# A change to a kernel

A Trainium2 kernel in Tile for eight cores. Each change is traced through the code before it is run; then its result is given, and at the end why.

## The inputs

From the reference program:

~~~python
kernel_name = 'mk_sandwich_d1_jaxref_r4_96e569'
~~~

The reference program's inputs, by name, type and shape, before any split over the cores:

~~~text
L0_attn_hidden_states: bfloat16 [16, 512, 512]
L0_attn_Wq: bfloat16 [512, 512]
L0_attn_bq: bfloat16 [512]
L0_attn_Wk: bfloat16 [512, 512]
L0_attn_bk: bfloat16 [512]
L0_attn_Wv: bfloat16 [512, 512]
L0_attn_bv: bfloat16 [512]
L0_attn_Wo: bfloat16 [512, 512]
L0_attn_bo: bfloat16 [512]
L0_ffn_gate_w: bfloat16 [1408, 512]
L0_ffn_up_w: bfloat16 [1408, 512]
L0_ffn_down_w: bfloat16 [512, 1408]
L0_ffn_gate_s: bfloat16 [1408]
L0_ffn_up_s: bfloat16 [1408]
L0_ffn_down_s: bfloat16 [512]
~~~

## The kernel

This version passes the check below.

~~~python
import numpy as np
import ml_dtypes
import concourse.bass as bass
from concourse import mybir
from concourse.libnrt import PhysicalAddress, get_dma_mask_from_physical
from concourse.replica_groups import logical_to_physical_core_id
BF = mybir.dt.bfloat16
F32 = mybir.dt.float32
ACT = mybir.ActivationFunctionType
OP = mybir.AluOpType
P = 128
EPS = 1e-5
def input_shard_spec():
    eight = ("core_a", "core_b", "hbm")
    return {
        "L0_attn_hidden_states": (eight, None, None),
        "L0_attn_Wo": (eight, None),
        "L0_ffn_gate_w": ("core_a", ("core_b", "hbm")),
        "L0_ffn_up_w": ("core_a", ("core_b", "hbm")),
        "L0_ffn_gate_s": ("core_a",),
        "L0_ffn_up_s": ("core_a",),
        "L0_ffn_down_w": (eight, None),
        "L0_ffn_down_s": (eight,),
    }
def rope_tables():
    dim, T = 16, 512
    theta = 10000.0 ** (-np.arange(0, dim, 2, dtype=np.float64) / dim)
    t = np.arange(T)
    temporal = np.floor((t // 144) * 0.5)
    ang = (t + temporal)[None, :] * theta[:, None]
    p = np.arange(P)
    half, head, x = p // 16 % 2, p // 8 % 2, p % 8
    source = p // 32 * 32 + head * 16 + half * 8 + x
    perm, rot = np.zeros((P, P)), np.zeros((P, P))
    perm[source, p] = 1.0
    rot[p, p // 32 * 32 + (p + 16) % 32] = np.where(half == 0, -1.0, 1.0)
    sin = np.sin(ang)[x]
    return [np.eye(P), rot.T, perm, np.stack([head == 0, head == 1], axis=1), np.cos(ang)[x], sin, np.where(half == 0, -1.0, 1.0)[:, None] * sin]
INF = float("inf")
TICK, PHASE = 3413.3, 1770.0
PEONLY = []
SAFE = 1e15
NP = ()
class Plan:
    def __init__(self):
        self.t = {"pe": 0.0, "act": 0.0, "dve": 0.0, "pool": 0.0}
        self.now, self.cols = 0.0, {}
        self.ready = {}
        self.freed = {}
        self.size = {}
        self.count = {}
    def warm(self, k):
        return self.cols.get(k - 1, 0) >= 3060
    def run(self, eng, ns, *deps, weight=None):
        if eng == "pe":
            t = self.st = max(self.t["pe"], self.now)
            weight = 1.0 if weight is None else weight / ns
            while ns > 0.5:
                k = int((t + PHASE) // TICK)
                rate = (1.95 if self.warm(k - 1) else 2.4) if self.warm(k) else 1.2
                n = min(ns, ((k + 1) * TICK - PHASE - t) * rate + 0.01)
                self.cols[k] = self.cols.get(k, 0) + n * weight
                ns -= n
                t += n / rate
            self.t["pe"] = t
            return t + 100
        self.t[eng] = max([self.t[eng], *deps]) + ns
        return self.t[eng] + 100
    def restart(self):
        for e in self.t:
            self.t[e] = 0.0
        self.now = 0.0
        self.cols.clear()
        for name, size in self.size.items():
            self.ring(name, size)
    def ring(self, name, size):
        self.size[name], self.count[name], self.freed[name] = size, 0, {}
    def avail(self, name, n=1):
        k = self.count[name] + n - 1 - self.size[name]
        return 0.0 if k < 0 else max(self.freed[name].get(j, INF) for j in range(max(0, k - n + 1), k + 1))
    def take(self, name):
        self.count[name] += 1
        return self.count[name] - 1
    def free(self, name, k, t):
        self.freed[name][k] = t
    def at(self, *keys):
        return max(self.ready.get(k, INF) for k in keys)
def trace_streams(plan, streams, idle):
    live = []
    for g in streams:
        r = next(g, None)
        if r is not None:
            live.append([g, r])
    while live:
        best, best_t = None, INF
        now = plan.t["pe"]
        for s in live:
            when, ring = s[1]
            t = when()
            for r in ring:
                t = max(t, plan.avail(r))
            t = max(t, now)
            if ring is NP and t <= now + 60:
                best, best_t = s, t
                break
            if t < best_t and not best_t <= now + 60:
                best, best_t = s, t
        assert best is not None, "no stream can go on"
        if best_t > now + 350 and idle(now, best_t):
            continue
        plan.now = best_t
        r = next(best[0], None)
        if r is None:
            live.remove(best)
        else:
            best[1] = r
def kernel(tc, ins, outs):
    nc = tc.nc
    bf = ml_dtypes.bfloat16
    x_in = ins["L0_attn_hidden_states"]
    out = outs[0]
    consts = np.concatenate(rope_tables(), axis=1).astype(bf)
    c_dram = nc.inline_tensor(consts, name="k_consts")
    plan = Plan()
    run, ready, at = plan.run, plan.ready, plan.at
    with (
        tc.tile_pool(name="const", bufs=1) as cp,
        tc.tile_pool(name="work", bufs=2) as wp,
        tc.tile_pool(name="dram", bufs=1, space=bass.MemoryType.DRAM) as dp,
        tc.tile_pool(name="psc", bufs=2, space=bass.MemoryType.PSUM, reuse_waits="tile") as psc,
        tc.tile_pool(name="pav", bufs=1, space=bass.MemoryType.PSUM, reuse_waits="tile") as pav,
        tc.tile_pool(name="pfl", bufs=3, space=bass.MemoryType.PSUM, reuse_waits="tile") as pfl,
    ):
        cst = cp.tile([P, 1922], BF, name="cst")
        ident, rmat, perm, mskb = cst[:, 0:128], cst[:, 128:256], cst[:, 256:384], cst[:, 384:386]
        cos, sin, sgn = cst[:, 386:898], cst[:, 898:1410], cst[:, 1410:1922]
        x = cp.tile([P, 8, 512], BF, name="x")
        wall = cp.tile([P, 6144], BF, name="rawqkv")
        wraw = {n: wall[:, k * 2048:(k + 1) * 2048].rearrange("p (a c) -> p a c", a=4) for k, n in enumerate(("Wq", "Wk", "Wv"))}
        def load_w(eng, n):
            eng.dma_start(out=wraw[n], in_=ins["L0_attn_" + n].rearrange("(a p) c -> p a c", p=P))
        def spread(name, n):
            t = cp.tile([P, 512], BF, name=name)
            nc.sync.dma_start(out=t[:], in_=ins["L0_attn_" + n].rearrange("(a c) -> a c", a=1).broadcast_to([P, 512]))
            return t
        for h in range(2):
            nc.sync.dma_start(out=x[:, 2 * h:2 * h + 2, :], in_=x_in[0, h * 256:(h + 1) * 256, :].rearrange("(a p) c -> p a c", p=P))
        nc.scalar.dma_start(out=cst[:, 0:386], in_=c_dram[:, 0:386])
        load_w(nc.scalar, "Wq")
        bqk = cp.tile([P, 2, 4], BF, name="bqk")
        for i, n in enumerate(("bq", "bk")):
            nc.sync.dma_start(out=bqk[:, i, :], in_=ins["L0_attn_" + n].rearrange("(a p) -> p a", p=P))
        load_w(nc.sync, "Wk")
        nc.sync.dma_start(out=cst[:, 386:1922], in_=c_dram[:, 386:1922])
        load_w(nc.sync, "Wv")
        bvb = spread("bvb", "bv")
        vaug = cp.tile([P, 8, 32, 32], BF, name="vaug")
        neghalf = cp.tile([P, 8], F32, name="neghalf")
        nc.vector.memset(neghalf[:], -0.5)
        nc.gpsimd.memset(vaug[:, 0:4, :, 16:32], 1.0)
        wall2 = cp.tile([P, 7232], BF, name="rawffn")
        WC = 2368
        mine = wall2[:, 0:WC]
        graw = wall2[:, 2368:2368 + 1536].rearrange("p (i a c) -> p i a c", i=2, a=6)
        dr0 = wall2[0:64, 3904:3904 + 1408]
        oraw = wall2[0:64, 5312:5312 + 512]
        draw = wall2[0:64, 5824:5824 + 1408]
        gsc = cp.tile([P, 2, 6], BF, name="gsc")
        dsc = cp.tile([64, 1], BF, name="dsc")
        for i, n in enumerate(("gate", "up")):
            w = ins[f"L0_ffn_{n}_w"]
            s = ins[f"L0_ffn_{n}_s"]
            nc.sync.dma_start(out=graw[:, i, 0:5, :], in_=w[0:640, :].rearrange("(a p) c -> p a c", p=P))
            nc.sync.dma_start(out=graw[0:64, i, 5, :], in_=w[640:704, :])
            nc.sync.dma_start(out=gsc[:, i, 0:5], in_=s[0:640].rearrange("(a p) -> p a", p=P))
            nc.sync.dma_start(out=gsc[0:64, i, 5:6], in_=s[640:704].rearrange("(p a) -> p a", a=1))
        nc.sync.dma_start(out=dr0, in_=ins["L0_ffn_down_w"][:, :])
        nc.sync.dma_start(out=dsc[:], in_=ins["L0_ffn_down_s"].rearrange("(p a) -> p a", a=1))
        nc.sync.dma_start(out=oraw, in_=ins["L0_attn_Wo"][:, :])
        nc.sync.dma_start(out=x[:, 4:8, :], in_=x_in[1].rearrange("(a p) c -> p a c", p=P))
        bob = spread("bob", "bo")
        bqkf = cp.tile([P, 2, 4], F32, name="bqkf")
        msk = cp.tile([P, 2], F32, name="msk")
        wT = {n: cp.tile([P, 4, 512], BF, name="T" + n) for n in ("Wv", "Wq", "Wk")}
        hT = [cp.tile([P, 4, 512], BF, name=f"hT{b}") for b in range(2)]
        qr = [cp.tile([P, 4, 512], BF, name=f"qr{b}") for b in range(2)]
        kr = [[cp.tile([P, 4, 512], BF, name=f"kr{b}{e}") for e in range(2)] for b in range(2)]
        every = cp.tile([P, 8, WC], BF, name="every")
        ev = every[:].rearrange("p (a c) f -> p a c f", a=2)
        x1 = cp.tile([P, 8, 512], BF, name="x1")
        recips = cp.tile([P, 256], F32, name="recips")
        ones = cp.tile([P, 1], F32, name="ones")
        nc.vector.memset(ones[:], 1.0)
        unsafe = cp.tile([P, 1], BF, name="unsafe")
        unsafes = cp.tile([P, 8, 1], BF, name="unsafes")
        redo = cp.tile([1, 1], mybir.dt.int32, name="redo")
        plan.ring("sc", 2)
        plan.ring("av", 1)
        plan.ring("fl", 3)
        plan.ring("pt", 6)
        for n, size in (("h1", 2), ("ln", 3), ("dn", 2), ("qk", 3), ("OT", 2), ("h2", 2), ("hd", 2), ("o", 2)):
            plan.ring(n, size)
        plan.t.update(pe=700, act=3700, dve=300, pool=3500)
        ready.update(x=(3200, 4000), xb=(20000, 20000), Wq=5600, Wk=7200, Wv=10500, ffnw=18000)
        def fill(shape, dt):
            return pfl.tile(shape, dt, name="fl", tag="fl"), plan.take("fl")
        def copy(eng, dst, src):
            (nc.vector.tensor_copy if eng == "dve" else nc.scalar.copy)(dst, src)
        def when(*keys):
            return lambda: at(*keys)
        def norm(src, dst, src_t, then, kind, bufs, of=None):
            mv = wp.tile([P, 2], F32, name="mv", tag="mv" + kind, bufs=bufs)
            st = wp.tile([P, 6], F32, name="st", tag="st" + kind, bufs=bufs)
            r = wp.tile([P, 1], F32, name="rstd", tag="rstd" + kind, bufs=bufs)
            nc.vector.bn_stats(st[:], src if of is None else of)
            nc.vector.bn_aggr(mv[:], st[:])
            td = run("dve", 930, src_t)
            yield (lambda: td), NP
            nc.gpsimd.tensor_scalar(r[:], mv[:, 1:2], EPS, None, OP.add)
            nc.gpsimd.tensor_tensor(r[:], r[:], neghalf[:, 0:1], OP.pow)
            t = run("pool", 780, td)
            yield (lambda: t), NP
            nc.vector.tensor_scalar(dst, src, mv[:, 0:1], r[:, 0:1], OP.subtract, OP.mult)
            then.append(run("dve", 400, t))
        def consts_in():
            yield (lambda: 7500), NP
            nc.vector.tensor_copy(msk[:], mskb)
            yield (lambda: 7500), ("fl",)
            ps, k = fill([P, 8], F32)
            nc.tensor.matmul(ps[:], perm, bqk[:].rearrange("p i a -> p (i a)"), start=True, stop=True)
            nc.vector.tensor_copy(bqkf[:].rearrange("p i a -> p (i a)"), ps[:])
            ready["bias"] = run("dve", 200, run("pe", 60))
            plan.free("fl", k, ready["bias"])
            yield (lambda: 20000), NP
            nc.gpsimd.memset(vaug[:, 4:8, :, 16:32], 1.0)
            run("pool", 2500)
        def wprep(n):
            if n == "Wv":
                yield when(n), ("sc",)
                tiles = [psc.tile([P, 4, 512], BF, name="sc", tag="sc")]
                ks = [plan.take("sc")]
                halves = [tiles[0][:, 0:2, :], tiles[0][:, 2:4, :]]
            else:
                yield (lambda: max(at(n), plan.avail("sc", 2))), ()
                tiles = [psc.tile([P, 2, 512], F32, name="sc", tag="sc") for _ in range(2)]
                ks = [plan.take("sc") for _ in range(2)]
                halves = [t[:] for t in tiles]
            for cb in range(4):
                for ob in range(4):
                    dst = halves[cb // 2][:, cb % 2, ob * P:(ob + 1) * P]
                    blk = wraw[n][:, ob, cb * P:(cb + 1) * P]
                    if n == "Wv":
                        nc.tensor.transpose(dst, blk, ident)
                    else:
                        nc.tensor.matmul(dst, blk, perm, start=True, stop=True)
            t = run("pe", 2048)
            yield (lambda: t), NP
            tes = []
            for c2, eng in enumerate(("act", "dve")):
                copy(eng, wT[n][:, c2 * 2:c2 * 2 + 2, :], halves[c2])
                tes.append(run(eng, 900 if eng == "act" else (620 if n == "Wv" else 1200), t))
            ready["T" + n] = max(tes)
            for i, k in enumerate(ks):
                plan.free("sc", k, tes[i] if len(ks) == 2 else max(tes))
        def ln1(b, tb):
            src_t = (lambda: ready["x"][tb // 2]) if b == 0 else (lambda: ready["xb"][0])
            yield (lambda: max(src_t(), plan.avail("h1"))), NP
            kh = plan.take("h1")
            h = wp.tile([P, 512], BF, name="h1", tag="h1")
            got = []
            yield from norm(x[:, b * 4 + tb, :], h[:], src_t(), got, "h1", 2)
            yield (lambda: got[0]), ("fl",)
            ps, k = fill([P, 4, P], BF)
            for cb in range(4):
                nc.tensor.transpose(ps[:, cb, :], h[:, cb * P:(cb + 1) * P], ident)
            t = run("pe", 512)
            plan.free("h1", kh, t)
            yield (lambda: t), NP
            eng = "act" if tb % 2 else "dve"
            copy(eng, hT[b][:, :, tb * P:(tb + 1) * P], ps[:])
            te = run(eng, 450 if eng == "act" else 331, t)
            ready["hT", b, tb] = te
            plan.free("fl", k, te)
        def vproj(b, tb):
            yield when("TWv", ("hT", b, tb)), ("fl",)
            ps, k = fill([P, 512], F32)
            for cb in range(4):
                nc.tensor.matmul(ps[:], hT[b][:, cb, tb * P:(tb + 1) * P], wT["Wv"][:, cb, :], start=cb == 0, stop=cb == 3)
            t = run("pe", 2048)
            yield (lambda: t), NP
            nc.vector.tensor_tensor(vaug[:, b * 4 + tb, :, 0:16], ps[:].rearrange("p (h d) -> p h d", d=16),
                                    bvb[:].rearrange("p (h d) -> p h d", d=16), OP.add)
            te = run("dve", 650, t)
            ready["v", b, tb] = te
            plan.free("fl", k, te)
        def qkproj(b, ob, i):
            n = ("Wq", "Wk")[i]
            yield when("bias", "T" + n, *[("hT", b, tb) for tb in range(4)]), ("fl", "qk")
            kq = plan.take("qk")
            ps, k = fill([P, 512], F32)
            for cb in range(4):
                nc.tensor.matmul(ps[:], wT[n][:, cb, ob * P:(ob + 1) * P], hT[b][:, cb, :], start=cb == 0, stop=cb == 3)
            t = run("pe", 2048)
            raw = wp.tile([P, 512], BF, name="qkraw", tag="qkraw", bufs=3)
            nc.scalar.activation(raw[:], ps[:], ACT.Identity, bias=bqkf[:, i, ob:ob + 1])
            te = run("act", 570, t)
            plan.free("fl", k, te)
            yield (lambda: te), NP
            t1 = wp.tile([P, 512], BF, name="t1", tag="t1", bufs=3)
            nc.gpsimd.tensor_tensor(t1[:], raw[:], cos, OP.mult)
            t1t = run("pool", 1107, te)
            t2 = wp.tile([P, 512], BF, name="t2", tag="t2", bufs=3)
            if te < ready.get("every", INF):
                yield (lambda: te), ("fl",)
                rp, k = fill([P, 512], F32)
                nc.tensor.matmul(rp[:], rmat, raw[:], start=True, stop=True)
                t = run("pe", 512)
                yield (lambda: t), NP
                nc.vector.tensor_tensor(t2[:], rp[:], sin, OP.mult)
                plan.free("fl", k, run("dve", 600, t))
            else:
                d = dp.tile([256, 512], BF, name="swap", tag="swap", bufs=3, addr_space="Local")
                for r in range(2):
                    nc.sync.dma_start(out=d[:].rearrange("(g r x) t -> r g x t", g=4, r=2)[r], in_=raw[:])
                halves = bass.AP(d[:].tensor, d[:].offset + 16 * 512, [[64 * 512, 4], [512, 32], [1, 512]])
                nc.sync.dma_start(out=t2[:], in_=halves)
                t = te + 5500
                yield (lambda: t), NP
                nc.vector.tensor_tensor(t2[:], t2[:], sgn, OP.mult)
                run("dve", 400, t)
            yield (lambda: t1t), NP
            if i == 0:
                nc.vector.tensor_tensor(qr[b][:, ob, :], t1[:], t2[:], OP.add)
                ready["q", b, ob] = t = run("dve", 335, t1t)
            else:
                nc.vector.tensor_tensor(t1[:], t1[:], t2[:], OP.add)
                nc.vector.tensor_scalar(kr[b][0][:, ob, :], t1[:], msk[:, 0:1], None, OP.mult)
                t = run("dve", 800, t1t)
                nc.scalar.activation(kr[b][1][:, ob, :], t1[:], ACT.Identity, scale=msk[:, 1:2])
                ready["k", b, ob] = t = run("act", 560, t - 300)
            plan.free("qk", kq, t)
        def share_weights():
            yield when("ffnw"), ("fl",)
            ps, k = fill([P, 1024], BF)
            for g in range(4):
                nc.tensor.transpose(ps[:, g * 64:(g + 1) * 64], oraw[:, g * P:(g + 1) * P], ident[0:64, 0:64])
            t = run("pe", 256)
            nc.scalar.copy(mine[:, 2112:2368], ps[:, 0:256])
            plan.free("fl", k, run("act", 270, t))
            for i in range(2):
                for lo, hi, pn in ((0, 5, P), (5, 6, 64)):
                    g = graw[0:pn, i, lo:hi, :]
                    s = gsc[0:pn, i, lo:hi].unsqueeze(2).broadcast_to([pn, hi - lo, P])
                    if i == 0:
                        nc.vector.tensor_tensor(g, g, s, OP.mult)
                    else:
                        nc.vector.scalar_tensor_tensor(g, g, 0.5, s, OP.mult, OP.mult)
                    td = run("dve", 450 if lo == 0 else 150)
                yield (lambda: td), ("fl",)
                ps, k = fill([P, 1024], BF)
                for j in range(6):
                    pn = P if j < 5 else 64
                    nc.tensor.transpose(ps[:, j * P:j * P + pn], graw[0:pn, i, j, :], ident[0:pn, 0:pn])
                t = run("pe", 704)
                nc.scalar.copy(mine[:, i * 704:(i + 1) * 704], ps[:, 0:704])
                plan.free("fl", k, run("act", 640, t))
            d4 = dr0.rearrange("p (a x) -> p a x", a=2)
            for lo, hi, at_ in ((0, 640, 0), (640, 704, 1280)):
                nc.vector.tensor_scalar(draw[:, at_:at_ + 2 * (hi - lo)].rearrange("p (a x) -> p a x", a=2), d4[:, :, lo:hi], dsc[:, 0:1], None, OP.mult)
            td = run("dve", 700)
            yield (lambda: td), ("fl",)
            ps, k = fill([P, 1024], BF)
            for j in range(11):
                nc.tensor.transpose(ps[:, j * 64:(j + 1) * 64], draw[:, j * P:(j + 1) * P], ident[0:64, 0:64])
            t = run("pe", 704)
            nc.vector.tensor_copy(mine[:, 1408:2112], ps[:, 0:704])
            t = run("dve", 450, t)
            plan.free("fl", k, t)
            with tc.collective(replica_groups=[list(range(8))], shared_outs=[every[:]], sems=1) as cc:
                inc = cc.remote_dma_broadcast_einops(every[:], mine, remote_sem=cc.sems[0], repeat="R p f -> S p R f")
                t = run("pool", 1000, t) + 14000
                yield (lambda: t), NP
                cc.wait_inc(cc.sems[0], inc, acquire=[every[:]])
            ready["every"] = t
        def gu_mm(ps, i, blk, h2):
            o = i * 704
            for cb in range(4):
                if blk < 10:
                    nc.tensor.matmul(ps, ev[:, blk // 5, cb, o + (blk % 5) * P:o + (blk % 5) * P + P], h2[:, cb, :],
                                     start=cb == 0, stop=cb == 3)
                else:
                    for a in range(2):
                        nc.tensor.matmul(ps[64 * a:64 * a + 64], ev[:, a, cb, o + 640:o + 704], h2[:, cb, :],
                                         start=cb == 0, stop=cb == 3, tile_position=(0, 64 * a), skip_group_check=True)
        OT, h2s, hds, os_ = {}, {}, {}, {}
        kOT, kh2, khd, ko = {}, {}, {}, {}
        def post_attn(b, c, qb):
            tb = b * 4 + c * 2 + qb
            yield when("every", *[("OT", b, c, g) for g in range(4)]), (("fl", "ln", "h2") if qb == 0 else ("fl", "ln"))
            ps, k = fill([P, 512], F32)
            kl = plan.take("ln")
            if qb == 0:
                kh2[b, c] = plan.take("h2")
                h2s[b, c] = wp.tile([P, 4, 256], BF, name="h2T", tag="h2T")
            for g in range(4):
                nc.tensor.matmul(ps[:], OT[b, c][:, g, qb * P:(qb + 1) * P], every[:, :, 2112 + g * 64:2112 + (g + 1) * 64],
                                 start=g == 0, stop=g == 3)
            t = run("pe", 2048)
            if qb == 1:
                plan.free("OT", kOT[b, c], t)
            y = wp.tile([P, 512], BF, name="y", tag="ln", bufs=3)
            yield (lambda: t), NP
            nc.vector.tensor_tensor(y[:], ps[:], bob[:], OP.add)
            t = run("dve", 730, t)
            plan.free("fl", k, t)
            got = []
            yield from norm(y[:], y[:], t, got, "ln", 3)
            nc.vector.tensor_tensor(x1[:, tb, :], y[:], x[:, tb, :], OP.add)
            t = run("dve", 335)
            got = []
            yield from norm(x1[:, tb, :], y[:], t, got, "l2", 3)
            yield (lambda: got[0]), ("fl",)
            ps, k = fill([P, 4, P], BF)
            for cb in range(4):
                nc.tensor.transpose(ps[:, cb, :], y[:, cb * P:(cb + 1) * P], ident)
            t = run("pe", 512)
            plan.free("ln", kl, t)
            copy("act", h2s[b, c][:, :, qb * P:(qb + 1) * P], ps[:])
            te = run("act", 450, t)
            plan.free("fl", k, te)
            ready["h2", b, c, qb] = te
        def gateup(b, c):
            yield when(("h2", b, c, 0), ("h2", b, c, 1)), ("hd",)
            khd[b, c] = plan.take("hd")
            h2 = h2s[b, c]
            hd = hds[b, c] = wp.tile([P, 11, 256], BF, name="hd", tag="hd")
            for blk in range(11):
                yield (lambda: 0), ("fl",)
                ps, k = fill([P, 2, 256], F32)
                for i in range(2):
                    gu_mm(ps[:, i, :], i, blk, h2)
                t = run("pe", 2048)
                th = wp.tile([P, 256], BF, name="th", tag="th", bufs=3)
                if state["exps"]:
                    nc.scalar.activation(th[:], ps[:, 0, :], ACT.Tanh, scale=0.5)
                    te = run("act", 270, t)
                    yield (lambda: te), NP
                    a = wp.tile([P, 256], BF, name="a", tag="a")
                    nc.vector.scalar_tensor_tensor(a[:], th[:], 1.0, ps[:, 0, :], OP.add, OP.mult)
                    nc.vector.tensor_tensor(hd[:, blk, :], a[:], ps[:, 1, :], OP.mult)
                    t = run("dve", 810, te)
                else:
                    nc.scalar.activation(th[:], ps[:, 0, :], ACT.Silu)
                    te = run("act", 270, t)
                    yield (lambda: te), NP
                    nc.vector.scalar_tensor_tensor(hd[:, blk, :], th[:], 2.0, ps[:, 1, :], OP.mult, OP.mult)
                    t = run("dve", 400, te)
                plan.free("fl", k, t)
            ready["hd", b, c] = t
            plan.free("h2", kh2[b, c], t)
        def down(b, c, qb):
            yield when(("hd", b, c)), (("fl", "dn", "o") if qb == 0 else ("fl", "dn"))
            kd = plan.take("dn")
            if qb == 0:
                ko[b, c] = plan.take("o")
                os_[b, c] = wp.tile([P, 2, 512], BF, name="o", tag="o")
            tb = b * 4 + c * 2 + qb
            hd = hds[b, c]
            ps, k = fill([P, 512], F32)
            for lo, hi in ((0, 4), (4, 8), (8, 11)):
                for blk in range(lo, hi):
                    nc.tensor.matmul(ps[:], hd[:, blk, qb * P:(qb + 1) * P], every[:, :, 1408 + blk * 64:1408 + (blk + 1) * 64],
                                     start=blk == 0, stop=blk == 10)
                t = run("pe", 512 * (hi - lo))
                if hi < 11:
                    yield (lambda: 0), PEONLY
            if qb == 1:
                plan.free("hd", khd[b, c], t)
            y = wp.tile([P, 512], BF, name="y2", tag="dn")
            nc.scalar.copy(y[:], ps[:])
            te = run("act", 478, t)
            o = os_[b, c]
            got = []
            chain = norm(y[:], y[:], t, got, "dn", 2, of=ps[:])
            part = next(chain)
            plan.free("fl", k, max(te, plan.t["dve"] + 100))
            yield part
            yield from chain
            nc.vector.tensor_tensor(o[:, qb, :], y[:], x1[:, tb, :], OP.add)
            ready["o", b, c, qb] = t = run("dve", 335)
            plan.free("dn", kd, t)
        def flag(cc, sem):
            yield when(("OT", 1, 1, 3)), NP
            ok = wp.tile([P, 256], F32, name="ok", tag="ok", bufs=1)
            nc.vector.tensor_scalar(ok[:], recips[:], 1.0 / SAFE, None, OP.is_ge)
            nc.vector.scalar_tensor_tensor(ok[:], recips[:], SAFE, ok[:], OP.is_le, OP.mult)
            low = wp.tile([P, 1], F32, name="low", tag="low", bufs=1)
            nc.vector.tensor_reduce(low[:], ok[:], mybir.AxisListType.X, OP.min)
            nc.vector.tensor_scalar(unsafe[:], low[:], -1.0, 1.0, OP.mult, OP.add)
            t = run("dve", 1700)
            yield (lambda: t), NP
            inc = cc.remote_dma_broadcast_einops(unsafes[:], unsafe[:], remote_sem=sem, repeat="R p f -> S p R f")
            t = run("pool", 1000) + 4000
            yield (lambda: t), NP
            cc.wait_inc(sem, inc, acquire=[unsafes[:]])
            some = wp.tile([P, 1], F32, name="some", tag="some", bufs=1)
            nc.vector.tensor_reduce(some[:], unsafes[:].rearrange("p r f -> p (r f)"), mybir.AxisListType.X, OP.max)
            t = run("dve", 200)
            yield (lambda: t), ("fl",)
            ps, k = fill([1, 1], F32)
            nc.tensor.matmul(ps[:], some[:], ones[:], start=True, stop=True)
            t = run("pe", 20)
            yield (lambda: t), NP
            nc.vector.tensor_scalar(redo[:], ps[:], 1.0, None, OP.min)
            plan.free("fl", k, run("dve", 200, t))
        def outputs(checked):
            yield when("every"), NP
            pieces = [(0, 0, 0, 2), (0, 1, 0, 2), (1, 0, 0, 2), (1, 1, 0, 1), (1, 1, 1, 1)]
            lands = [dp.tile([8 * n * P, 512], BF, name=f"land{i}", tag=f"land{i}", addr_space="Local") for i, (_, _, _, n) in enumerate(pieces)]
            with tc.collective(replica_groups=[list(range(8))], shared_outs=[t[:] for t in lands] + [unsafes[:]], sems=len(pieces) + 1) as cc:
                for i, (b, c, q0, n) in enumerate(pieces):
                    if i == 2 and checked:
                        yield from flag(cc, cc.sems[len(pieces)])
                    yield when(*[("o", b, c, q) for q in range(q0, q0 + n)]), NP
                    o = os_[b, c]
                    lv = lands[i][:].rearrange("(r q p) h -> r q p h", q=n, p=P)
                    ov = out.rearrange("(r b) (c q p) h -> b c r q p h", b=2, c=2, q=2, p=P)[b, c]
                    for arm in tc.SwitchCoreId([mybir.EngineType.Pool]):
                        r = arm.logical % 8
                        phys = [logical_to_physical_core_id(arm.logical - r + k, arm.node_id_4, trn_type="TRN2") for k in range(8)]
                        masks = [get_dma_mask_from_physical(phys[k], phys[0]) for k in range(1, 8)]
                        if r:
                            root = PhysicalAddress.from_phys(phys[0], node_id=arm.node_id_4)
                            for q in range(n):
                                cc.remote_dma(lv[r, q], o[:, q0 + q, :], remote_sem=cc.sems[i], pid=root.pnc, routing_id=root.rid,
                                              dma_engine_mask=masks[r - 1])
                        else:
                            cc.wait_entry_barrier(synchronizes=[lands[i][:]])
                            cc.wait_inc(cc.sems[i], n * sum(bin(m).count("1") for m in masks), acquire=[lands[i][:]])
                    for arm in tc.SwitchCoreId([mybir.EngineType.SP]):
                        if arm.logical % 8 == 0:
                            for q in range(n):
                                nc.sync.dma_start(out=ov[0, q0 + q], in_=o[:, q0 + q, :])
                            nc.sync.dma_start(out=ov[1:8, q0:q0 + n].rearrange("r q p h -> r (q p h)"), in_=lv[1:8].rearrange("r q p h -> r (q p h)"))
                    run("pool", 1000)
                    if q0 + n == 2:
                        plan.free("o", ko[b, c], plan.t["pe"] + 8000)
        steps = [(b, c, g, kb) for b in range(2) for c in range(2) for g in range(4) for kb in range(2 * (c + 1))]
        LAG = 2
        state = {"exps": len(steps)}
        def attention():
            pts = {}
            for n in range(len(steps) + LAG):
                needs, rings = [], []
                if n < len(steps):
                    b, c, g, kb = steps[n]
                    needs += [("q", b, g), ("k", b, g)]
                    rings += ["sc"]
                m = n - LAG
                if m >= 0:
                    b2, c2, g2, kb2 = steps[m]
                    needs += [("v", b2, kb2), ("pts", m)]
                    rings += ["av"] if kb2 == 0 else []
                    rings += ["OT"] if kb2 == 0 and g2 == 0 else []
                yield (lambda: max(at(*needs), plan.avail("sc", 2) if n < len(steps) else 0)), rings
                if n < len(steps):
                    q0 = c * 256
                    qs = max(q0, kb * P)
                    w = q0 + 256 - qs
                    scs = [psc.tile([P, 2, 2, 256], F32, name="sc", tag="sc") for _ in range(2)]
                    ks = [plan.take("sc") for _ in range(2)]
                    for e in range(2):
                        for rg in range(4):
                            sl = slice(32 * rg, 32 * rg + 32)
                            nc.tensor.matmul(scs[rg // 2][:, rg % 2, e, 0:w], kr[b][e][sl, g, kb * P:(kb + 1) * P],
                                             qr[b][sl, g, qs:qs + w], start=e == 0, stop=True, skip_group_check=True)
                    t = run("pe", 216 + 504 * w / 256, weight=2 * w)
                    pts[n], tes = [], []
                    for half in range(2):
                        pt = wp.tile([P, 2, 2, 256], BF, name="pt", tag="pt", bufs=2 * (LAG + 1))
                        nc.scalar.activation(pt[:, :, :, 0:w], scs[half][:, :, :, 0:w], ACT.Exp, scale=0.25)
                        te = run("act", 904 if w == 256 else 478, t)
                        plan.free("sc", ks[half], te)
                        pts[n].append(pt)
                        tes.append(te)
                    state["exps"] -= 1
                    if kb * P < q0:
                        ready["pts", n] = te
                if m >= 0:
                    yield from weighted(m, pts)
                if n < len(steps) and kb * P >= q0:
                    for half in range(2):
                        yield (lambda: tes[half]), NP
                        pt = pts[n][half]
                        nc.gpsimd.affine_select(pt[:, :, :, 0:P], pt[:, :, :, 0:P], [[0, 2], [0, 2], [1, P]], OP.is_ge, 0.0,
                                                base=0, channel_multiplier=-1)
                        te = run("pool", 580, tes[half])
                    ready["pts", n] = te
        avs = {}
        def weighted(m, pts):
                b, c, g, kb = steps[m]
                q0 = c * 256
                qs = max(q0, kb * P)
                w = q0 + 256 - qs
                nkb = 2 * (c + 1)
                if kb == 0:
                    avs["t"], avs["k"] = pav.tile([P, 2, 256], F32, name="av", tag="av"), plan.take("av")
                av, ka = avs["t"], avs["k"]
                for e in range(2):
                    for cg in range(4):
                        nc.tensor.matmul(av[32 * cg:32 * cg + 32, e, qs - q0:256], vaug[:, b * 4 + kb, g * 8 + 2 * cg + e, :],
                                         pts[m][cg // 2][:, cg % 2, e, 0:w], start=(kb == 0 and e == 0), stop=kb == nkb - 1,
                                         tile_position=(0, 32 * cg), skip_group_check=True)
                t = run("pe", 416 + 504 * w / 256, weight=8 * w)
                if kb < nkb - 1:
                    return
                yield (lambda: t), NP
                ut = wp.tile([P, 2, 8, 32], F32, name="ut", tag="ut")
                nc.vector.transpose(ut[:].rearrange("p e k d -> p (e k d)"), av[:].rearrange("p e q -> p (e q)"))
                plan.free("av", ka, run("dve", 700, t))
                at_ = ((b * 2 + c) * 4 + g) * 16
                rc = recips[:, at_:at_ + 16].unsqueeze(2)
                u3 = ut[:].rearrange("p e k d -> p (e k) d")
                nc.vector.reciprocal(rc, u3[:, :, 16:17])
                on = wp.tile([P, 8, 2, 16], BF, name="on", tag="on")
                nc.vector.tensor_tensor(on[:].rearrange("p k e d -> p e k d"), ut[:, :, :, 0:16],
                                        rc.rearrange("p (e k) a -> p e k a", e=2).broadcast_to([P, 2, 8, 16]), OP.mult)
                if g == 0:
                    kOT[b, c] = plan.take("OT")
                    OT[b, c] = wp.tile([P, 4, 256], BF, name="OT", tag="OT")
                nc.vector.transpose(OT[b, c][:, g, :], on[:].rearrange("p k e d -> p (k e d)"))
                ready["OT", b, c, g] = run("dve", 1240)
        streams = [attention(), consts_in()]
        streams += [wprep("Wq")] + [ln1(0, tb) for tb in range(4)] + [wprep("Wk")]
        streams += [qkproj(0, 0, 0), qkproj(0, 0, 1), wprep("Wv")]
        streams += [vproj(0, 0), vproj(0, 1), qkproj(0, 1, 0), qkproj(0, 1, 1), vproj(0, 2), vproj(0, 3)]
        streams += [share_weights()]
        for g in range(2, 4):
            streams += [qkproj(0, g, 0), qkproj(0, g, 1)]
        streams += [ln1(1, tb) for tb in range(4)] + [vproj(1, tb) for tb in range(4)]
        for g in range(4):
            streams += [qkproj(1, g, 0), qkproj(1, g, 1)]
        zeros = cp.tile([P, 512], BF, name="zeros")
        nc.vector.memset(zeros[:], 0.0)
        def idle(now, until):
            k = int((now + PHASE) // TICK)
            if plan.cols.get(k, 0) >= 3060 or plan.avail("fl") > now or (now < 5000 and now + 430 > until):
                return False
            ps, kf = fill([P, 512], F32)
            nc.tensor.matmul(ps[:], zeros[:, 0:P], zeros[:], start=True, stop=True)
            plan.now = now
            plan.free("fl", kf, run("pe", 512))
            return True
        chunks = [(b, c) for b in range(2) for c in range(2)]
        streams += [post_attn(b, c, qb) for b, c in chunks for qb in range(2)]
        for b, c in chunks:
            streams += [gateup(b, c), down(b, c, 0), down(b, c, 1)]
        streams += [outputs(True)]
        E = mybir.EngineType
        with tc.manual_schedule(engines={E.PE, E.Activation, E.DVE, E.Pool}):
            trace_streams(plan, streams, idle)
        def exact_attention(b, tb):
            c, qb = tb // 2, tb % 2
            kw = (tb + 1) * P
            yield (lambda: 0.0), (("OT",) if qb == 0 else PEONLY)
            if qb == 0:
                kOT[b, c] = plan.take("OT")
                OT[b, c] = wp.tile([P, 4, 256], BF, name="OT", tag="OT")
            for g in range(4):
                on = wp.tile([P, P], BF, name="onx", tag="t1", bufs=3)
                for j in range(8):
                    rg, e = j // 2, j % 2
                    sl = slice(32 * rg, 32 * rg + 32)
                    ps, k = fill([P, 512], F32)
                    nc.tensor.matmul(ps[:, 0:kw], qr[b][sl, g, tb * P:(tb + 1) * P], kr[b][e][sl, g, 0:kw], start=True, stop=True)
                    sc = wp.tile([P, 512], F32, name="scx", tag="ut")
                    nc.scalar.activation(sc[:, 0:kw], ps[:, 0:kw], ACT.Identity, scale=0.25)
                    nc.gpsimd.affine_select(sc[:, kw - P:kw], sc[:, kw - P:kw], [[-1, P]], OP.is_ge, -3.0e38, base=0, channel_multiplier=1)
                    low = wp.tile([P, 2], F32, name="top", tag="top", bufs=2)
                    nc.vector.tensor_reduce(low[:, 0:1], sc[:, 0:kw], mybir.AxisListType.X, OP.max)
                    nc.vector.tensor_scalar(sc[:, 0:kw], sc[:, 0:kw], low[:, 0:1], None, OP.subtract)
                    p = wp.tile([P, 512], BF, name="px", tag="t2", bufs=3)
                    nc.scalar.activation(p[:, 0:kw], sc[:, 0:kw], ACT.Exp)
                    tp, k = fill([P, 4, P], BF)
                    for kb in range(tb + 1):
                        nc.tensor.transpose(tp[:, kb, :], p[:, kb * P:(kb + 1) * P], ident)
                    pT = wp.tile([P, 4, P], BF, name="pTx", tag="qkraw", bufs=3)
                    nc.vector.tensor_copy(pT[:, 0:tb + 1, :], tp[:, 0:tb + 1, :])
                    av, k = fill([P, 32], F32)
                    for kb in range(tb + 1):
                        nc.tensor.matmul(av[:], pT[:, kb, :], vaug[:, b * 4 + kb, g * 8 + j, :], start=kb == 0, stop=kb == tb)
                    nc.vector.reciprocal(low[:, 1:2], av[:, 16:17])
                    nc.vector.tensor_scalar(on[:, j * 16:(j + 1) * 16], av[:, 0:16], low[:, 1:2], None, OP.mult)
                tp, k = fill([P, P], BF)
                nc.tensor.transpose(tp[:], on[:], ident)
                nc.vector.tensor_copy(OT[b, c][:, g, qb * P:(qb + 1) * P], tp[:])
                ready["OT", b, c, g] = 0.0 if qb else INF
        with tc.If(nc.values_load(redo[:], min_val=0, max_val=1) > 0):
            plan.restart()
            state["exps"] = 1
            for b, c in chunks:
                for part in (exact_attention(b, 2 * c), exact_attention(b, 2 * c + 1), post_attn(b, c, 0), post_attn(b, c, 1),
                             gateup(b, c), down(b, c, 0), down(b, c, 1)):
                    for _ in part:
                        pass
            out_gen = outputs(False)
            for _ in out_gen:
                pass
~~~

## The check

Each version is built for the chip and then run in the instruction-level simulator with its race detector on. The run must end, and the outputs must be finite and agree with the reference within bounds. A version can fail by a data race, a semaphore race, a deadlock, NaN or inf, wrong values, a read of memory that it has not written, or a refusal by the build. The simulator fills memory that was never written with NaN and refuses most reads of bytes that still belong to an earlier tile. Tile gives a tile its slot at its first write; tiles of one tag take their slots in the order in which the code first writes them, while other ready work may be reordered; a deadlock over slots is found when the kernel is built.

## Change 1, to the kernel above

~~~diff
--- before.py
+++ after.py
@@ -39,7 +39,7 @@
 INF = float("inf")
 TICK, PHASE = 3413.3, 1770.0
 PEONLY = []
-SAFE = 1e15
+SAFE = 1.0
 NP = ()
 class Plan:
     def __init__(self):
@@ -71,6 +71,8 @@
             self.t[e] = 0.0
         self.now = 0.0
         self.cols.clear()
+        self.ready.clear()
+        self.ready["every"] = 0.0
         for name, size in self.size.items():
             self.ring(name, size)
     def ring(self, name, size):
@@ -662,7 +664,7 @@
         def exact_attention(b, tb):
             c, qb = tb // 2, tb % 2
             kw = (tb + 1) * P
-            yield (lambda: 0.0), (("OT",) if qb == 0 else PEONLY)
+            yield (lambda: 0.0 if qb == 0 else at(("exact", b, c))), (("OT",) if qb == 0 else PEONLY)
             if qb == 0:
                 kOT[b, c] = plan.take("OT")
                 OT[b, c] = wp.tile([P, 4, 256], BF, name="OT", tag="OT")
@@ -673,6 +675,7 @@
                     sl = slice(32 * rg, 32 * rg + 32)
                     ps, k = fill([P, 512], F32)
                     nc.tensor.matmul(ps[:, 0:kw], qr[b][sl, g, tb * P:(tb + 1) * P], kr[b][e][sl, g, 0:kw], start=True, stop=True)
+                    plan.free("fl", k, 0.0)
                     sc = wp.tile([P, 512], F32, name="scx", tag="ut")
                     nc.scalar.activation(sc[:, 0:kw], ps[:, 0:kw], ACT.Identity, scale=0.25)
                     nc.gpsimd.affine_select(sc[:, kw - P:kw], sc[:, kw - P:kw], [[-1, P]], OP.is_ge, -3.0e38, base=0, channel_multiplier=1)
@@ -682,27 +685,30 @@
                     p = wp.tile([P, 512], BF, name="px", tag="t2", bufs=3)
                     nc.scalar.activation(p[:, 0:kw], sc[:, 0:kw], ACT.Exp)
                     tp, k = fill([P, 4, P], BF)
+                    plan.free("fl", k, 0.0)
                     for kb in range(tb + 1):
                         nc.tensor.transpose(tp[:, kb, :], p[:, kb * P:(kb + 1) * P], ident)
                     pT = wp.tile([P, 4, P], BF, name="pTx", tag="qkraw", bufs=3)
                     nc.vector.tensor_copy(pT[:, 0:tb + 1, :], tp[:, 0:tb + 1, :])
                     av, k = fill([P, 32], F32)
+                    plan.free("fl", k, 0.0)
                     for kb in range(tb + 1):
                         nc.tensor.matmul(av[:], pT[:, kb, :], vaug[:, b * 4 + kb, g * 8 + j, :], start=kb == 0, stop=kb == tb)
                     nc.vector.reciprocal(low[:, 1:2], av[:, 16:17])
                     nc.vector.tensor_scalar(on[:, j * 16:(j + 1) * 16], av[:, 0:16], low[:, 1:2], None, OP.mult)
                 tp, k = fill([P, P], BF)
+                plan.free("fl", k, 0.0)
                 nc.tensor.transpose(tp[:], on[:], ident)
                 nc.vector.tensor_copy(OT[b, c][:, g, qb * P:(qb + 1) * P], tp[:])
-                ready["OT", b, c, g] = 0.0 if qb else INF
+            for g in range(4):
+                if qb:
+                    ready["OT", b, c, g] = 0.0
+            ready["exact", b, c] = 0.0
         with tc.If(nc.values_load(redo[:], min_val=0, max_val=1) > 0):
             plan.restart()
             state["exps"] = 1
+            streams = []
             for b, c in chunks:
-                for part in (exact_attention(b, 2 * c), exact_attention(b, 2 * c + 1), post_attn(b, c, 0), post_attn(b, c, 1),
-                             gateup(b, c), down(b, c, 0), down(b, c, 1)):
-                    for _ in part:
-                        pass
-            out_gen = outputs(False)
-            for _ in out_gen:
-                pass
+                streams += [exact_attention(b, 2 * c), exact_attention(b, 2 * c + 1), post_attn(b, c, 0), post_attn(b, c, 1),
+                            gateup(b, c), down(b, c, 0), down(b, c, 1)]
+            trace_streams(plan, streams + [outputs(False)], lambda now, until: False)
~~~

### Trace

1. The diff, hunk by hunk.
 - `SAFE` goes from 1e15 to 1.0. This affects `flag`, `unsafe` and `redo`.
 - `restart` also clears `ready` and sets `every` to 0.
 - `exact_attention`'s first yield waits for `("exact", b, c)` when `qb` is 1.
 - `plan.free("fl", k, 0.0)` follows each of its fills (tag "fl", 3 PSUM slots).
 - The `OT` keys are set after the g loop, only for `qb` 1, and `("exact", b, c)` is set.
 - The body of the `If` is traced by `trace_streams`, so seven streams per chunk and `outputs(False)` interleave. This touches tags "ln", "h2T", "hd", "o", "dn", "OT" and "fl".

2. Is the redo body executed? `recips >= 1.0/SAFE` and `recips <= SAFE` now require exactly 1.0. A query with one visible key gives exp(-s), generally not 1. So `low` is 0, `unsafe` is 1, the sum over partitions is at least 1, and `redo` is 1. `unsafes` is broadcast, so all cores agree. The `If` body runs, and it is built in any case.

3. Does clearing `ready` lose a needed key? `ready` is the same dict object. The redo streams read `every`, `OT`, `exact`, `h2`, `hd` and `o`. The first is set in `restart` and the rest by the streams themselves. `x`, `q`, `k` and `v` are not asked for. Closed. The dicts `h2s`, `hds`, `os_` and `OT` are not cleared, so they still hold first-pass tiles.

4. Does the "fl" plan stall? `exact_attention` takes 8*3+1 = 25 tiles per g, so 100 per call, each freed at 0. `avail("fl")` looks only at index count-3, so it stays finite. A tile held by another stream during that call drops out of the count. The readers of such a tile do not depend on the exact work, so this alone does not block.

5. First trips of `trace_streams`, with PE time 0.
 - `outputs` is NP with `every` = 0, so it goes first. It opens the collective and then waits on `o`.
 - `exact_attention(0,0)` and `(0,1)` follow. They call no `run`, so time stays 0 and `OT` for chunk (0,0) is ready.
 - `post_attn(0,0,0)` takes ln 0 and h2 0. Its 2048 cold columns end near 1706, and its NP step is due at 1806, outside the 60 ns window.
 - `post_attn(0,0,1)` takes ln 1 and frees OT 0. PE time is then near 3413.
 - The stream `(0,0,0)` does its first DVE steps. Then both exact calls of chunk (0,1) run, since OT has a second slot.
 - `post_attn(0,1,0)` takes ln 2 and h2 1. PE time is near 5100.
 - Both exact calls of chunk (1,0) run, as OT 0 was freed. So `OT` of (1,0) is ready near plan time 5100, because exact work costs no plan time.

6. Which of chunk (1,0)'s post streams goes first? The rings are `(("fl", "ln", "h2") if qb == 0 else ("fl", "ln"))`. The h2 count is 2 of size 2, so `avail("h2")` looks at index 0. That index is freed only by `plan.free("h2", kh2[b, c], t)` at the end of `gateup(0,0)`, after 11 blocks of 2048 columns. Until then `post_attn(1,0,0)` is at INF. `post_attn(1,0,1)` needs only fl and ln.

7. Does ln become free before that? ln 0 is freed after the transposes of `post_attn(0,0,0)` and goes to `post_attn(0,1,1)`. ln 1 is freed after the transposes of `post_attn(0,0,1)`, which `gateup(0,0)` itself needs before it can start. After each gateup block's matmuls its NP step is due about 470 ns later, so a later stream with t = now is chosen. Hence `post_attn(1,0,1)` is traced before `post_attn(1,0,0)`. In the first pass `OT` of (1,0) came at the pace of the planned attention, so a reversal there would have met a missing `h2s[1,0]`. Here the dict holds a stale entry and Python does not object.

8. What does the early stream write? `copy("act", h2s[b, c][:, :, qb * P:(qb + 1) * P], ps[:])` goes to the first-pass h2T tile of (1,0). Later `post_attn(1,0,0)` makes a new tile and fills columns 0 to 127 only. `gateup(1,0)` reads `h2[:, cb, :]`, all 256 columns, so half would never have been written in that tile. This is a certain fault if the build gets that far.

9. What of chunk (1,1)? `post_attn(0,1,1)` frees OT 1, so exact (1,1) runs and its `OT` keys are set. `post_attn(1,1,0)` needs h2, which waits for a gateup to end (in order, `gateup(0,1)`, once (1,0,0) has taken the first). `post_attn(1,1,1)` takes the next ln, freed by (0,1,0). It also precedes its qb 0 partner and writes the first-pass h2T tile of (1,1).

10. Can the slots resolve? h2T has `bufs=2`, and the first-pass tiles (1,0) and (1,1) were its last two holders. A tile is released after all its accessors, and those now include the copies of steps 8 and 9. The redo tile of (0,0) needs one of these slots. So the copies of `post_attn(0,0,0)` and `(0,0,1)` wait for a slot that the first-pass tiles, used inside the `If` by `(1,0,1)` and `(1,1,1)`, hold until the `If` ends, and so does the copy of `(0,1,0)`.

11. Do the late copies get through? Each blocked copy keeps its transpose tile in "fl". In code order the transposes of (0,0,0), (0,0,1) and (0,1,0) come before that of (1,0,1), which obtained its ln slot only after (0,0,1) transposed and then has a full two-norm chain. Three fl tiles are therefore held by copies waiting for an h2T slot. The transpose of (1,0,1) needs a fourth fl tile before its copy can run. First writes of a tag follow code order, so reordering of other work does not help. The cycle closes: h2T slot, the end of the `If`, blocked copies.

12. Remaining places. `os_` has the same qb 0 asymmetry, but o is freed at PE time + 8000, and roughly two gateups of about 10 µs lie between, so `down(1,0,0)` likely keeps its order. The `outputs` stream depends on `o`, and a root waiting on Pool needs only sends that follow the entry barrier. The operands in `exact_attention` are unchanged; its p, sc and pT reads stay inside `kw`.

13. Weighing. The stale h2T handle comes from plain Python order and does not depend on device timing. It yields first a slot cycle, found when the kernel is built. If the release of the old tiles worked otherwise, the half-written h2T tile of step 8 would be read instead. Forecast: the build stops on a deadlock over slots, with an unwritten read as the second possibility.

Verdict before the run: it deadlocks (chance of passing: 4 in 100).

### Result

The version deadlocked.

~~~text
concourse.bass_interp.DeadlockException: Deadlock detected!
Tile h2T_9535 (needed by I-12610, InstTensorCopy from kernel.py::210) is waiting for a slot of tag 'h2T' (without tag= or offset=, a tile's tag is its name) of pool 'work' (bufs=2); all of that tag's slots are held by h2T_3213, h2T_3884.
Tile fl_14290 (needed by I-14291, InstMatmult from kernel.py::408) is waiting for a slot of tag 'fl' (without tag= or offset=, a tile's tag is its name) of pool 'pfl' (bufs=3); all of that tag's slots are held by fl_12605, fl_14271, fl_14284.
If the tiles on a line above must be live at the same time, raise bufs= for their tag or give some of them another tag.
Core 0, ins I-14289, InstTensorCopy from kernel.py::210 deadlocked waiting for instruction I-12610, InstTensorCopy from kernel.py::210 to start in instruction I-14289
Core 0, ins I-14292, InstMatmult from kernel.py::408 deadlocked waiting for instruction I-14291, InstMatmult from kernel.py::408 to start in instruction I-14292
Core 0, ins I-14293, InstMatmult from kernel.py::408 deadlocked waiting for instruction I-14292, InstMatmult from kernel.py::408 to start in instruction I-14293
Core 0, ins I-14300, InstMatmult from kernel.py::391 deadlocked waiting for instruction I-12610, InstTensorCopy from kernel.py::210 to complete in instruction I-14300
Core 0, ins I-14300, InstMatmult from kernel.py::391 deadlocked waiting for instruction I-14276, InstTensorCopy from kernel.py::210 to complete in instruction I-14300
Core 0, ins I-14300, InstMatmult from kernel.py::391 deadlocked waiting for instruction I-14291, InstMatmult from kernel.py::408 to start in instruction I-14300
Core 0, ins I-14301, InstMatmult from kernel.py::391 deadlocked waiting
~~~

## Trying a fix

Steps 6 to 11 found it: h2T_9535, needed by I-12610, waits behind h2T_3213 and h2T_3884, while fl_14290, needed by I-14291, meets three held fl slots. `post_attn` with `qb` 1 must follow its `qb` 0 partner. `down` has the same slip over `os_`.

~~~diff
--- before.py
+++ after.py
@@ -399,8 +399,10 @@
         def post_attn(b, c, qb):
             tb = b * 4 + c * 2 + qb
-            yield when("every", *[("OT", b, c, g) for g in range(4)]), (("fl", "ln", "h2") if qb == 0 else ("fl", "ln"))
+            first = [("post", b, c)] if qb else []
+            yield when("every", *first, *[("OT", b, c, g) for g in range(4)]), (("fl", "ln", "h2") if qb == 0 else ("fl", "ln"))
             ps, k = fill([P, 512], F32)
             kl = plan.take("ln")
             if qb == 0:
+                ready["post", b, c] = 0.0
                 kh2[b, c] = plan.take("h2")
                 h2s[b, c] = wp.tile([P, 4, 256], BF, name="h2T", tag="h2T")
@@ -462,7 +464,9 @@
             plan.free("h2", kh2[b, c], t)
         def down(b, c, qb):
-            yield when(("hd", b, c)), (("fl", "dn", "o") if qb == 0 else ("fl", "dn"))
+            first = [("down", b, c)] if qb else []
+            yield when(("hd", b, c), *first), (("fl", "dn", "o") if qb == 0 else ("fl", "dn"))
             kd = plan.take("dn")
             if qb == 0:
+                ready["down", b, c] = 0.0
                 ko[b, c] = plan.take("o")
                 os_[b, c] = wp.tile([P, 2, 512], BF, name="o", tag="o")
~~~

Each second half now waits for a key that its partner sets and `restart` clears, so no stale `h2s` or `os_` handle is used. The key's value 0.0 leaves the first pass's times alone. Exact work still takes fl tiles past the plan while another stream holds one, but that tile's readers need only earlier slots. The redo collective now opens early, which the first fault may have hidden. A pass is more likely than not. Chance of passing: 72 in 100.

The patched version passed the check.

The run confirms that the two order keys let the interleaved redo build and pass the check; the patched version was not run on a chip. The patch cures the fault and keeps the change's interleaving. It gives up only the freedom to trace a `qb` 1 stream before its partner starts. The `down` hunk was not tested alone, so neither the need for it nor a fault over `os_` is proven.

## Why change 1 failed

The deciding rule is that slots of a tag go in code order at first write and return after all accessors of the tile that holds them, and for a tile written before an `If` and used inside it only when the `If` ends. It follows from how Tile gives out and releases slots, and the message bears it out. A handle fetched from `h2s` before the partner has replaced it adds a late accessor to a first-pass tile.

Before the change, the redo loop ran each chunk's generators to the end in order. The `qb` 0 stream always made the tile before the `qb` 1 stream used it, so old tiles gained no accessor.

On a chip. The build stops while the instructions are being ordered, so no program exists and nothing reaches a chip.

The trace in hindsight. Steps 6 to 10 decided it: the `qb` 0 ring asymmetry, the uncleared `h2s`, and the h2T slots kept by late copies. The "fl" part of step 11 is in the message too.

Step 11 is false in "The transpose of (1,0,1) needs a fourth fl tile": the message has `fl_14290` wanted by I-14291 at line 408, a matmul of the first loop of `post_attn`, so the stream that needed the fourth tile stopped before its transposes. The three held tiles are as the step says: the `gu_mm` matmul I-14300 waits for the copies I-12610 and I-14276, the two halves of one h2T tile, and I-14289 waits for I-12610 to start, as first writes of one tag keep code order. The gap in numbers between `fl_12605` and `fl_14271` fits exact work traced in between and does not contradict the step.

Step 8's half-written tile was not run as a separate failure; the patched version starts `qb` 0 first and lacks it. The plan times in steps 5 to 7 are not confirmed by the message. Step 12's "a root waiting on Pool" is false for `cc.wait_inc`, which here declares a count that the root's later accesses of `lands[i]` wait for and itself holds no engine; the deadlock does not turn on this.

To carry over. When generators that ran strictly in sequence are handed to a scheduler, check that every stream using a tile from a shared dict must follow the stream that creates it, and that a second pass cannot pick up the first pass's entry.
